# A change to a kernel

A Trainium2 kernel in raw Bass. Each change is traced through the code before it is run; then its result is given, and at the end why.

## The reference

~~~python
import numpy as np
import jax
import jax.numpy as jnp
def _softmax(x, axis=-1):
    return jax.nn.softmax(x, axis=axis)
def _gelu(x):
    return jax.nn.gelu(x, approximate=True)
def _silu(x):
    return jax.nn.silu(x)
def _sigmoid(x):
    return jax.nn.sigmoid(x)
def _layernorm(x, axis=-1, eps=1e-05):
    m = jnp.mean(x, axis=axis, keepdims=True)
    v = jnp.var(x, axis=axis, keepdims=True)
    return (x - m) / jnp.sqrt(v + eps)
def _scatter_add(tgt, idx, src, axis=0):
    return tgt.at[idx].add(src)
def _segment_sum(src, seg, n):
    return jax.ops.segment_sum(src, seg, n)
kernel_name = 'mk_adj_preln_d1_adj_r2_3937d6'
def setup_inputs(seed: int=0):
    np.random.seed(seed)
    _w = jnp.asarray
    def _rec_inputs():
        import jax
        import jax.numpy as jnp
        _gk = jax.random.key(seed)
        x = 7.22e-05 + 1 * jax.random.normal(jax.random.fold_in(_gk, 1), (8, 2048, 128), jnp.float32)
        _a = jax.random.bernoulli(jax.random.fold_in(_gk, 2), 0.000976562, (2048, 2048))
        _a = jnp.logical_or(_a, jnp.swapaxes(_a, -1, -2))
        _a = jnp.logical_or(_a, jnp.eye(2048, dtype=bool))
        _af = _a.astype(jnp.float32)
        _af = _af * jax.random.uniform(jax.random.fold_in(_gk, 3), (2048, 2048), jnp.float32, 0.05, 0.119748)
        adj = _af
        return (x, adj)
    x, adj = _rec_inputs()
    def _L0_gnn_setup():
        import jax, jax.numpy as jnp
        import numpy as np
        B, N, F_IN, F_OUT = (8, 2048, 128, 128)
        key = jax.random.key(seed)
        k1, k2, k3 = jax.random.split(key, 3)
        H = jax.random.normal(k1, (B, N, F_IN), dtype=jnp.float32)
        W = jax.random.normal(k2, (F_IN, F_OUT), dtype=jnp.float32) * (1.0 / np.sqrt(F_IN))
        A = jax.random.normal(k3, (N, N), dtype=jnp.float32) * (1.414 * np.sqrt(2.0 / (N + N)))
        return {'H': H, 'W': W, 'A': A}
    _L0_gnn_all = _L0_gnn_setup()
    _L0_gnn_in = {k: v for k, v in _L0_gnn_all.items() if k in ('W',)}
    del _L0_gnn_all
    return {'x': x, 'adj': adj, 'L0_gnn_W': _L0_gnn_in['W']}
def reference(x, adj, L0_gnn_W):
    import jax
    import jax.numpy as jnp
    def _L0_gnn_ref(H, W, A):
        import jax, jax.numpy as jnp
        import numpy as np
        B, N, F_IN, F_OUT = (8, 2048, 128, 128)
        HW = jnp.einsum('bnf,fo->bno', H, W)
        A_norm = jax.nn.relu((A + A.T) * 0.5)
        D = jnp.sum(A_norm, axis=1)
        D_safe = jnp.where(D > 0, D, 1.0)
        d_inv_sqrt = jnp.where(D > 0, D_safe ** (-0.5), 0.0)
        DAD = d_inv_sqrt[:, None] * A_norm * d_inv_sqrt[None, :]
        L_norm = jnp.eye(N, dtype=H.dtype) - DAD
        out = jnp.einsum('nm,bmo->bno', L_norm, HW)
        return jax.nn.relu(out)
    h = jnp.maximum(_layernorm(x, axis=-1), 0.0)
    x = x + _L0_gnn_ref(h, L0_gnn_W, adj)
    return x
_drawn_inputs = setup_inputs
def setup_inputs(seed=0):
    import zlib
    import numpy as np
    out = dict(_drawn_inputs(seed))
    spreads = {}
    factors = {}
    for name, (base, spread) in spreads.items():
        noise = np.random.default_rng([zlib.crc32(name.encode()), seed]).standard_normal(out[name].shape)
        drawn = base * np.exp(spread * noise) if base else spread * noise
        out[name] = jnp.asarray(drawn.astype(out[name].dtype))
    for name, factor in factors.items():
        out[name] = (out[name] * factor).astype(out[name].dtype)
    return out
~~~

## The kernel

This version passes the check below. Parts that the changes do not touch are left out, as marked.

~~~python
from contextlib import ExitStack
import concourse.bass as bass
from concourse import mybir
from concourse.alu_op_type import AluOpType as ALU
F32 = mybir.dt.float32
F16 = mybir.dt.float16
U32 = mybir.dt.uint32
ACT = mybir.ActivationFunctionType
AX_X = mybir.AxisListType.X
P = 128
GRP = 4
WIDE = GRP * P
EPS = 1e-5
H_SCALE = 2.0 ** 10
W_SCALE = 2.0 ** 10
G_SCALE = 2.0 ** -16
L_EXP = 11
DVE_MIRRORS = [(1, 3), (1, 3), (1, 3), (1, 3), (1, 3), (1, 3)]
LN_BATCH = 2
LN_SLOTS = 4
LN_OPS = 5
LN_RING = 3
STAT_AHEAD = 11
LN_STEP = 1
SPARES = 2
LEAD = 6
PAIR = 2
IDLE_TURNS = (6, 8)
W_AT = (7, 10)
ADD_AT = (9, 12)
STORE_AT = (11, 14)
FIRST_W_AT = (3, 6)
FORM_AT = (1, 3, 5)
FORM_HI = (2, 4, 6)
FORM_LO = (3, 5, 7)
FORM_OUT = (5, 7, 9)
CHAIN_HI = (3, 4, 5)
CHAIN_LO = (4, 5, 6)
PAIR_AT = (4, 5)
SUM_AT = (2, 5, 6)
W_PART_AT = ((4, 3), (6, 3), (7, 4), (8, 4))
ACCS = 6
SUMS = 3
POOL_UNITS = (4, 6)
EARLY_LO = {6: [4, 5]}
DSV_AT = (9, 12)
LATE_H = -0.5
H_EARLY = [-8, -7, -6, -6, -5, -5, LATE_H, LATE_H]
FORM_SLOTS = 4
PLAIN_ACCS = 4
def gnn_layer(nc, x, adj, w, out):
    B, N, F = x.shape
    T = N // P
    G = T // GRP
    QUARTERS = B // PAIR
    UNITS = T // PAIR
    HALF = T // 2
    PLAIN = QUARTERS * G // 2
    SLOTS = T * PLAIN
    PLAIN_TILES = PLAIN * PAIR
    TILES = 2 * PLAIN_TILES
    STEPS = T * G // 2
    PIECES = G * T
    T3_FROM = PIECES - HALF
    ORDER = [1, 2, 6, 3, 5, 7, 4]
    PARTS = QUARTERS * len(ORDER)
    assert (QUARTERS, F, w.shape[1]) == (4, P, P)
    RSTD_SCALE = H_SCALE * F ** 0.5
# ... lines 69 to 72 left out
    def by_dve(s, k):
        p = pairs.index(s)
        return sum(len(ks) for ks in DVE_MIRRORS[:p]) + DVE_MIRRORS[p].index(k) + 1
    def by_act(s, k):
        p = pairs.index(s)
        return sum(GRP - len(ks) for ks in DVE_MIRRORS[:p]) + [c for c in range(GRP) if c not in DVE_MIRRORS[p]].index(k) + 1
    mirrors_at = {s: [p for p in pairs if done[p] == s] for s in range(len(steps))}
    FRONT = len(steps)
    x_step = [0, 0, 0, 0, 1, 1, 2, 2]
    stat_slot = [-10, -10, -10, -10, -9, -9, -8, -8]
    h_slot = H_EARLY
    h_slot += [13, 15, 18, 20, 23, 25, 28, 31]
    h_slot += [T * 2 + 1 + 4 * k for k in range(UNITS)] + [T * 4 + 1 + 4 * k for k in range(UNITS)]
    stat_slot += [max(h_slot[UNITS + k - k % LN_BATCH] - STAT_AHEAD, 0) + k % LN_BATCH for k in range(3 * UNITS)]
    pair_slot = {stat_slot[u]: u // LN_BATCH for u in range(UNITS + LN_BATCH - 1, QUARTERS * UNITS, LN_BATCH)}
    form_slot = [33 + 10 * i for i in range(HALF)]
    first_pair_slot = [T * (PLAIN - 1) + 2, T * (PLAIN - 1) + 7]
    h_at, stat_at = {}, {}
    for u in range(QUARTERS * UNITS):
        h_at.setdefault(h_slot[u], []).append(u)
        stat_at.setdefault(stat_slot[u], []).append(u)
    assert [u for slot in sorted(h_at) for u in h_at[slot]] == list(range(QUARTERS * UNITS))
    assert [u for slot in sorted(stat_at) for u in stat_at[slot]] == list(range(QUARTERS * UNITS))
    def tile_of(e):
        if e < PLAIN_TILES:
            s, b = e // PAIR, e % PAIR
            return PAIR * (s // 2) + b, s % 2
        q, c = (e - PLAIN_TILES) // 4, (e - PLAIN_TILES) % 4
        b, j = [(0, 0), (0, 1), (1, 1), (1, 0)][c]
        return PAIR * q + b, 2 + j
# ... lines 103 to 106 left out
    t_forms = nc.dram_tensor("t_forms", (3, HALF, P, 2 * WIDE), F16, kind="Internal").ap()
    with ExitStack() as ctx:
        def sb(name, shape, dt=F32):
            return ctx.enter_context(nc.sbuf_tensor(name, shape, dt))
        def sem(name):
            return ctx.enter_context(nc.semaphore(name))
        S = sb("S", [P, T, N])
        L16 = S[:].bitcast(F16)
        hbuf = sb("hbuf", [P, QUARTERS * UNITS, 2, WIDE], F16)
# ... lines 116 to 138 left out
        ps = ctx.enter_context(nc.psum_tensor("ps", [P, 8, WIDE], F32))
        p1_v, w_u = (work[:, i, :] for i in (2, 3))
        pair_buf = work[:, 0:2, :]
        def summed(q, k):
            return ps[:, part_bank(q, k), :]
        T_BANK, XN_BANK = 4, 5
        def x_buf(u, b0=0, b1=GRP):
            home = hbuf[:, u + 2 * UNITS if u < 2 * UNITS else u].rearrange("p c w -> p (c w)").bitcast(F32)
            return home[:, b0 * P:b1 * P]
        def xn_buf(u, b0=0, b1=GRP):
            return x_buf(u, b0, b1) if u < UNITS else ps[:, XN_BANK, b0 * P:b1 * P]
        def piece_of(t):
            if t < STEPS:
                return t % T, t // T
            if t >= T3_FROM:
                return t - T3_FROM, 3
            i, r = (t - STEPS) // 3, (t - STEPS) % 3
            return [(i, 2), (i + HALF, 2), (i + HALF, 3)][r]
        def upper(t):
            mt, g = piece_of(t)
            return L16[:, mt, (2 * g + 1) * WIDE:(2 * g + 2) * WIDE]
        def l_hi(t):
            return spare[:, t, :] if t < SPARES else upper(t - SPARES)
        def l_lo(t):
            mt, g = piece_of(t)
            return L16[:, mt, 2 * g * WIDE:(2 * g + 1) * WIDE]
        def s_piece(t):
            mt, g = piece_of(t)
            return S[:, mt, g * WIDE:(g + 1) * WIDE]
        def chain_of(name, i):
            return T3_FROM + i if name == "T3" else STEPS + 3 * i + ["B11", "B21", "B22"].index(name)
        def back_lo(f, i):
            return l_lo([T, 0, T + HALF][f] + i)
        def back_hi(f, i):
            if f == 2 and i >= HALF - SPARES:
                return upper(HALF + i)
            return upper([T, 0, T + HALF][f] + i)
        def b_operand(k, i):
            if k in (4, 5, 6):
                f = {5: 0, 6: 1, 4: 2}[k]
                return back_hi(f, i), back_lo(f, i)
            t = chain_of({1: "B11", 2: "B21", 3: "B22", 7: "T3"}[k], i)
            return l_hi(t), l_lo(t)
# ... lines 182 to 193 left out
        def a_operand(q, k, i):
            if k in (1, 2, 4):
                at = {1: 0, 2: 2, 4: 3}[k] * P
                return [hbuf[:, q * UNITS + i, part, at:at + P] for part in range(2)]
            a, c = {7: (0, 0), 5: (0, 1), 3: (1, 0), 6: (1, 1)}[k]
            return [a_home(q, a, part, i // 2)[:, i % 2, c * P:(c + 1) * P] for part in range(2)]
# ... lines 200 to 259 left out
        rstd_ready = sem("rstd_ready")
        xn2_ready = sem("xn2_ready")
        sum_ready = sem("sum_ready")
        prod_scaled = sem("prod_scaled")
        def wait_x(eng, u):
            if u < 2 * UNITS:
                eng.wait_ge(x_in[u], 16 * PAIR)
            else:
                eng.wait_ge(x2_in[u % 4], 16 * PAIR * ((u - 2 * UNITS) // 4 + 1))
        def wait_xn(eng, u):
            if u < UNITS:
                eng.wait_ge(xn_ready, u + 1)
            else:
                eng.wait_ge(xn2_ready, u - UNITS + 1)
        def wait_h_lo(eng, count):
            first, last = POOL_UNITS
            if first < count <= last:
                eng.wait_ge(h_lo_pool, count - first)
            else:
                eng.wait_ge(h_lo_ready, count if count <= first else count - (last - first))
        def acc_bank(e):
            if e < PLAIN_TILES:
                return e % PLAIN_ACCS
            q, c = (e - PLAIN_TILES) // 4, (e - PLAIN_TILES) % 4
            return part_bank(q, [2, 3, 7, 4][c])
        def part_at(q, k):
            return len(ORDER) * q + ORDER.index(k)
        def part_bank(q, k):
            return part_at(q, k) % ACCS
        def wait_sum(eng, e):
            if e < PLAIN_TILES:
                eng.wait_ge(acc_done, e + 1)
            else:
                q, c = (e - PLAIN_TILES) // 4, (e - PLAIN_TILES) % 4
                eng.wait_ge([c11_ready, c12_ready, c22_ready, c21_ready][c], q + 1)
        def wait_spilled(eng):
            for s in t_out:
                eng.wait_ge(s, 16 * 3 * HALF // FORM_SLOTS)
        def pair_in(r):
            q, k = r // len(ORDER), r % len(ORDER)
            if k < 2:
                return q * (UNITS // 2) + 2 + k
            return (q + 1) * (UNITS // 2) + PAIR_AT.index(k) if k in PAIR_AT and q + 1 < QUARTERS else None
        def w_at(r, i):
            q, k = r // len(ORDER), r % len(ORDER)
            if r == 0 and i in FIRST_W_AT:
                return [PLAIN_TILES - 2 + FIRST_W_AT.index(i)]
            if r == PARTS - 1 and i == HALF - 1:
                return [TILES - 2]
            tiles = [PLAIN_TILES + 4 * q + W_PART_AT.index((k, i))] if (k, i) in W_PART_AT else []
            if q and (k + len(ORDER), i) in W_PART_AT:
                tiles.append(PLAIN_TILES + 4 * (q - 1) + W_PART_AT.index((k + len(ORDER), i)))
            return tiles
        def taken_in(r):
            q, k = r // len(ORDER), r % len(ORDER)
            e = PLAIN_TILES + 4 * q
            if r == 1:
                return [e - 2, e - 1]
            if r == PARTS - 1:
                return [e + 1]
            return [e] if k == 5 else [e - 3 + k] if q and k < 3 else []
        def dsv_slot(e):
            g = tile_of(e)[1]
            return g % 2, g + 1
        block = ctx.enter_context(nc.Block())
        @block.sync
        def _(sp):
            def load_x(u):
                done = x_in[u] if u < 2 * UNITS else x2_in[u % 4]
                for i in range(PAIR):
                    sp.dma_start(x_buf(u, PAIR * i, PAIR * (i + 1)).rearrange("p (b f) -> p b f", b=PAIR),
                                 x_v[u // UNITS, u % UNITS, i]).then_inc(done, 16)
            def load_sums(e):
                b, g = tile_of(e)
                sp.dma_start(sums[:, e % SUMS, :].rearrange("p (i f) -> p i f", i=GRP),
                             x_rows[b, g]).then_inc(sums_in[e % SUMS], 16)
            def store_sums(e):
                b, g = tile_of(e)
                sp.wait_ge(sum_ready, e + 1)
                sp.dma_start(out_rows[b, g],
                             sums[:, e % SUMS, :].rearrange("p (i f) -> p i f", i=GRP)).then_inc(out_done[e % SUMS], 16)
            def load_adj(i, j):
                whole = (i, j) != steps[-1]
                for k0, done in [(0, adj_in[i][j])] if whole else [(0, adj_in[i][j]), (GRP // 2, adj_half)]:
                    k1 = GRP if whole else k0 + GRP // 2
                    sp.dma_start(S[:, GRP * i + k0:GRP * i + k1, j * WIDE:(j + 1) * WIDE],
                                 adj_v[i][:, k0:k1, j * WIDE:(j + 1) * WIDE]).then_inc(done, 16)
            sp.dma_start(w_raw, w).then_inc(w_in, 16)
            for s, (i, j) in enumerate(steps):
                load_adj(i, j)
                if i < j:
                    load_adj(j, i)
                for u in range(UNITS):
                    if x_step[u] == s:
                        load_x(u)
            for u in range(UNITS, 2 * UNITS):
                load_x(u)
            for e in range(SUMS):
                load_sums(e)
            def reload_x(k):
                sp.wait_ge(h_hi_ready, k + 1)
                wait_h_lo(sp, k + 1)
                if k >= 4:
                    sp.wait_ge(x2_in[k % 4], 16 * PAIR * (k // 4))
                load_x(2 * UNITS + k)
            def spill_form(n):
                sp.wait_ge(t_hi_ready, n + 1)
                sp.wait_ge(t_lo_ready, n + 1)
                sp.dma_start(t_forms[n % 3, n // 3], form16[:, n % FORM_SLOTS, :]).then_inc(t_out[n % FORM_SLOTS], 16)
            def reload_form(f):
                wait_spilled(sp)
                mt, g = piece_of([T, 0, T + HALF][f])
                lo, hi = slice(2 * g * WIDE, (2 * g + 1) * WIDE), slice((2 * g + 1) * WIDE, (2 * g + 2) * WIDE)
                back = t_forms[f].rearrange("i p (h c) -> h p i c", h=2)
                own = HALF - SPARES if f == 2 else HALF
                sp.dma_start(L16[:, mt:mt + own, hi], back[0, :, 0:own]).then_inc(t_in[f], 16)
                if own < HALF:
                    sp.dma_start(L16[:, T - SPARES:T, WIDE:2 * WIDE], back[0, :, own:HALF]).then_inc(t_in[f], 16)
                sp.dma_start(L16[:, mt:mt + HALF, lo], back[1]).then_inc(t_in[f], 16)
            def result(e):
                store_sums(e)
                if e + SUMS < TILES:
                    sp.wait_ge(out_done[e % SUMS], 16 * (e // SUMS + 1))
                    load_sums(e + SUMS)
            for k in range(UNITS):
                reload_x(k)
            for tau in range(SLOTS):
# ... lines 387 to 391 left out
                for i in range(HALF):
                    for f in range(3):
                        if form_slot[i] + FORM_OUT[f] == tau:
                            spill_form(3 * i + f)
            sp.wait_ge(acc_done, PLAIN_TILES - PAIR)
            reload_form(1)
            sp.wait_ge(acc_done, PLAIN_TILES)
# ... lines 399 to 405 left out
        def _(pool):
            nc.gpsimd.memset(ident[:], 0.0).then_inc(ident_zero, 1)
            nc.gpsimd.memset(mhalf[:], -0.5).then_inc(ident_zero, 1)
            pool.wait_ge(ident_zero, 2)
            nc.gpsimd.affine_select(out=ident[:], in_=ident[:], compare_op=ALU.not_equal, fill=1.0, base=0,
                                    pattern=[[-1, P]], channel_multiplier=1).then_inc(ident_ready, 1)
            def normalise(first):
                k = first // LN_BATCH
                slot = first % LN_SLOTS
                neg_mean, v, y, t = (lnt[:, k % LN_RING, i, :] for i in range(4))
                mean_e, m2_e, mean_o, m2_o = (stats[:, slot:slot + LN_BATCH, :, i].rearrange("p u b -> p (u b)")
                                              for i in (1, 2, 4, 5))
                at = LN_OPS * k
                pool.wait_ge(stats_ready, first + LN_BATCH)
                if first >= UNITS + LN_RING * LN_BATCH:
                    pool.wait_ge(xn2_ready, first - (LN_RING - 1) * LN_BATCH - UNITS)
                nc.gpsimd.tensor_tensor(t, mean_e, mean_o, ALU.subtract).then_inc(ln_halves, 1)
                nc.gpsimd.tensor_tensor(neg_mean, mean_e, mean_o, ALU.add).then_inc(ln_halves, 1)
                nc.gpsimd.tensor_tensor(v, m2_e, m2_o, ALU.add).then_inc(ln_halves, 1)
                pool.wait_ge(ln_halves, 6 * k + 1)
                nc.gpsimd.tensor_tensor(t, t, t, ALU.mult).then_inc(ln_halves, 1)
                pool.wait_ge(ln_halves, 6 * k + 2)
                nc.gpsimd.tensor_scalar(neg_mean, neg_mean, -0.5, 0.0, ALU.mult, ALU.add).then_inc(ln_halves, 1)
                pool.wait_ge(ln_halves, 6 * k + 4)
                nc.gpsimd.tensor_scalar(t, t, 0.25 * F, EPS * F, ALU.mult, ALU.add).then_inc(ln_halves, 1)
                pool.wait_ge(ln_halves, 6 * k + 6)
                nc.gpsimd.tensor_tensor(v, v, t, ALU.add).then_inc(ln_v_ready, 1)
                pool.wait_ge(ln_v_ready, k + 1)
                nc.gpsimd.tensor_tensor(y, v, mhalf[:], ALU.pow).then_inc(ln_chain, 1)
                pool.wait_ge(ln_chain, at + 1)
                nc.gpsimd.tensor_tensor(t, v, y, ALU.mult).then_inc(ln_chain, 1)
                pool.wait_ge(ln_chain, at + 2)
                nc.gpsimd.tensor_tensor(t, t, y, ALU.mult).then_inc(ln_chain, 1)
                pool.wait_ge(ln_chain, at + 3)
                nc.gpsimd.tensor_scalar(t, t, -0.5 * RSTD_SCALE, 1.5 * RSTD_SCALE, ALU.mult, ALU.add).then_inc(ln_chain, 1)
                pool.wait_ge(ln_chain, at + 4)
                nc.gpsimd.tensor_tensor(y, y, t, ALU.mult).then_inc(ln_chain, 1)
                pool.wait_ge(ln_chain, at + 5)
                if first >= UNITS:
                    nc.gpsimd.tensor_tensor(neg_mean, neg_mean, y, ALU.mult).then_inc(rstd_ready, 1)
                    return
                for u in range(first, first + LN_BATCH):
                    for b in range(GRP):
                        c = (u - first) * GRP + b
                        last = nc.gpsimd.tensor_scalar(xn_buf(u, b, b + 1), x_buf(u, b, b + 1), neg_mean[:, c:c + 1],
                                                       y[:, c:c + 1], ALU.add, ALU.mult)
                    last.then_inc(xn_raw if POOL_UNITS[0] <= u < POOL_UNITS[1] else xn_ready, 1)
                    if not POOL_UNITS[0] <= u < POOL_UNITS[1]:
                        continue
                    pool.wait_ge(xn_raw, u - POOL_UNITS[0] + 1)
                    nc.gpsimd.tensor_scalar(xn_buf(u), xn_buf(u), 0.0, None, ALU.max).then_inc(xn_ready, 1)
            def scale_rows(g):
                if g >= 2:
                    pool.wait_ge(prod_taken, PLAIN_TILES - PAIR * (4 - g) + PAIR)
                nc.gpsimd.tensor_tensor(
                    dsv[:, g % 2, :].rearrange("p (i f) -> p i f", i=GRP),
                    svec[:].unsqueeze(1).to_broadcast([P, GRP, P]),
                    dpos[:, GRP * g:GRP * (g + 1)].unsqueeze(2).to_broadcast([P, GRP, P]),
                    ALU.mult).then_inc(dsv_ready, 1)
            def add_x(e):
                pool.wait_ge(prod_taken, e + 1)
                pool.wait_ge(sums_in[e % SUMS], 16 * (e // SUMS + 1))
                nc.gpsimd.tensor_tensor(sums[:, e % SUMS, :], res[:, e % 2, :], sums[:, e % SUMS, :],
                                        ALU.add).then_inc(sum_ready, 1)
            def split_h_lo(u):
                pool.wait_ge(h_hi_ready, u + 1)
                nc.gpsimd.tensor_tensor(hbuf[:, u, 1, :], xn_buf(u), hbuf[:, u, 0, :], ALU.subtract).then_inc(h_lo_pool, 1)
            for u in range(0, UNITS, LN_BATCH):
                normalise(u)
                for v in EARLY_LO.get(u, []):
                    split_h_lo(v)
            for tau in range(SLOTS):
                if tau in DSV_AT:
                    if tau == DSV_AT[0]:
                        pool.wait_ge(d_ready, 2)
                    scale_rows(DSV_AT.index(tau))
                if tau - LN_STEP in pair_slot:
# ... lines 483 to 491 left out
        def _(act):
            act.wait_ge(ident_ready, 1)
            nc.scalar.activation(gmax[:, 3:4], ident[:, 0:1], ACT.Sqrt)
            def relu_s(s, k):
                i, j = steps[s]
                n = GRP * j + k
                act.wait_ge(a_added, GRP * s + k + 1)
                piece = S[:, n, i * WIDE:(i + 1) * WIDE]
                nc.scalar.activation(piece, piece, ACT.Relu, accum_out=deg_part[:, n, i:i + 1]).then_inc(s_ready, 1)
            def take_mirror(s, k):
                i, j = steps[s]
                r = GRP * i + k
                act.wait_ge(m_turned, GRP * pairs.index(s) + k + 1)
                nc.scalar.activation(S[:, r, j * WIDE:(j + 1) * WIDE], ps[:, 4 + k, :], ACT.Copy,
                                     accum_out=deg_part[:, r, j:j + 1]).then_inc(m_taken_act, 1)
            def normalise(u):
                k = u // LN_BATCH
                neg_mean, y = (lnt[:, k % LN_RING, i, :] for i in (0, 2))
                act.wait_ge(rstd_ready, k - UNITS // LN_BATCH + 1)
                if u > UNITS:
                    wait_h_lo(act, u)
                for b in range(GRP):
                    c = u % LN_BATCH * GRP + b
                    last = nc.scalar.activation(xn_buf(u, b, b + 1), x_buf(u, b, b + 1), ACT.Relu,
                                                bias=neg_mean[:, c:c + 1], scale=y[:, c:c + 1])
                last.then_inc(xn2_ready, 1)
            def split_h_hi(u):
                wait_xn(act, u)
                nc.scalar.activation(hbuf[:, u, 0, :], xn_buf(u), ACT.Relu).then_inc(h_hi_ready, 1)
            def split_l_hi(t):
                if t >= SPARES:
                    act.wait_ge(l_lo_ready, t - SPARES + 1)
                mt, g = piece_of(t)
                if mt // GRP == g:
                    act.wait_ge(s_diag, mt + 1)
                if t >= T3_FROM:
                    act.wait_ge(t3_ready, t - T3_FROM + 1)
                    nc.scalar.activation(l_hi(t), s_piece(t), ACT.Copy).then_inc(l_hi_ready, 1)
                else:
                    nc.scalar.activation(l_hi(t), s_piece(t), ACT.Copy, scale=dneg[:, mt:mt + 1]).then_inc(l_hi_ready, 1)
            def scale_b12(i):
                b12 = s_piece(chain_of("T3", i))
                nc.scalar.activation(b12, b12, ACT.Copy, scale=dneg[:, i:i + 1]).then_inc(b12_ready, 1)
            def split_t_hi(n):
                act.wait_ge(t_ready, n + 1)
                if n >= FORM_SLOTS:
                    act.wait_ge(t_out[n % FORM_SLOTS], 16 * (n // FORM_SLOTS))
                nc.scalar.activation(form16[:, n % FORM_SLOTS, 0:WIDE], ps[:, T_BANK, :], ACT.Copy).then_inc(t_hi_ready, 1)
            def split_pair_hi(n):
                q, p = n // (UNITS // 2), n % (UNITS // 2)
                act.wait_ge(s_chain, 5 * (n + 1))
                if q:
                    act.wait_ge(part_done, part_at(q - 1, 3) + 1)
                else:
                    act.wait_ge(acc_done, PLAIN_TILES - PAIR)
                for a in range(2):
                    last = nc.scalar.activation(a_home(q, a, 0, p), pair_buf[:, :, 2 * a * P:2 * (a + 1) * P], ACT.Copy)
                last.then_inc(s_hi_ready, 1)
            def copy_p1(q):
                act.wait_ge(part_done, len(ORDER) * q + 1)
                if q:
                    act.wait_ge(c22_ready, q)
                else:
                    wait_spilled(act)
                nc.scalar.activation(p1_v, summed(q, 1), ACT.Copy).then_inc(p1_copied, 1)
            def split_g_hi(e):
                wait_sum(act, e)
                if e >= 2:
                    act.wait_ge(prod_done, e - 1)
                nc.scalar.activation(g16[:, e % 2, 0, :], ps[:, acc_bank(e), :], ACT.Copy,
                                     scale=G_SCALE).then_inc(g_hi_ready, 1)
            for s in range(len(steps)):
                for k in range(GRP):
                    relu_s(s, k)
                    for p in mirrors_at[s]:
                        if k not in DVE_MIRRORS[pairs.index(p)]:
                            take_mirror(p, k)
                for u in h_at.get(s - FRONT, []):
                    split_h_hi(u)
            act.wait_ge(deg_safe, 1)
            nc.scalar.activation(deg[:, 1, :], dsafe[:], ACT.Sqrt).then_inc(deg_root, 1)
            for u in h_at.get(LATE_H, []):
                split_h_hi(u)
            act.wait_ge(d_ready, 1)
            for t in range(LEAD):
                split_l_hi(t)
            for tau in range(SLOTS):
                s = tau // T
                if s and tau % T < PAIR:
                    split_g_hi(PAIR * (s - 1) + tau % T)
                if tau + LEAD < STEPS:
                    split_l_hi(tau + LEAD)
                for u in h_at.get(tau, []):
                    if u >= UNITS:
                        normalise(u)
                    split_h_hi(u)
                for i in range(HALF):
                    if form_slot[i] == tau:
                        scale_b12(i)
                    for f in range(3):
                        if form_slot[i] + FORM_HI[f] == tau:
# ... lines 593 to 617 left out
        def _(dve):
            def statistics(u):
                wait_x(dve, u)
                if u >= LN_SLOTS:
                    dve.wait_ge(ln_v_ready, (u - LN_SLOTS) // LN_BATCH + 1)
                for b in range(GRP):
                    last = nc.vector.bn_stats(stats[:, u % LN_SLOTS, b, :], x_buf(u, b, b + 1))
                last.then_inc(stats_ready, 1)
            def split_h_lo(u):
                dve.wait_ge(h_hi_ready, u + 1)
                nc.vector.scalar_tensor_tensor(hbuf[:, u, 1, :], xn_buf(u), 0.0, hbuf[:, u, 0, :], ALU.max,
                                               ALU.subtract).then_inc(h_lo_ready, 1)
            def add_transposed(s, k):
                i, j = steps[s]
                dve.wait_ge(a_turned, GRP * s + (k + 1 if i < j else GRP))
                piece = S[:, GRP * j + k, i * WIDE:(i + 1) * WIDE]
                nc.vector.tensor_tensor(piece, ps[:, k, :], piece, ALU.add).then_inc(a_added, 1)
            def take_mirror(s, k):
                i, j = steps[s]
                r = GRP * i + k
                dve.wait_ge(m_turned, GRP * pairs.index(s) + k + 1)
                nc.vector.tensor_scalar(S[:, r, j * WIDE:(j + 1) * WIDE], ps[:, 4 + k, :], 0.0, None, ALU.max, ALU.add,
                                        accum_out=deg_part[:, r, j:j + 1]).then_inc(m_taken_dve, 1)
            def take_diag(mt):
                d = S[:, mt, mt * P:(mt + 1) * P]
                nc.vector.scalar_tensor_tensor(d, ident[:], dminus[:, mt:mt + 1], d, ALU.mult, ALU.add).then_inc(s_diag, 1)
            def split_l_lo(t):
                dve.wait_ge(l_hi_ready, t + 1)
                if t >= T3_FROM:
                    nc.vector.tensor_tensor(l_lo(t), s_piece(t), l_hi(t), ALU.subtract).then_inc(l_lo_ready, 1)
                else:
                    mt = piece_of(t)[0]
                    nc.vector.scalar_tensor_tensor(l_lo(t), s_piece(t), dneg[:, mt:mt + 1], l_hi(t), ALU.mult,
                                                   ALU.subtract).then_inc(l_lo_ready, 1)
# ... lines 652 to 664 left out
            def third_form(i):
                mt = i + HALF
                dve.wait_ge(t_ready, 3 * i + 1)
                b12 = s_piece(chain_of("T3", i))
                nc.vector.scalar_tensor_tensor(b12, s_piece(chain_of("B22", i)), dneg[:, mt:mt + 1], b12, ALU.mult,
                                               ALU.subtract).then_inc(t3_ready, 1)
            def split_t_lo(n):
                dve.wait_ge(t_hi_ready, n + 1)
                nc.vector.tensor_tensor(form16[:, n % FORM_SLOTS, WIDE:2 * WIDE], ps[:, T_BANK, :],
                                        form16[:, n % FORM_SLOTS, 0:WIDE], ALU.subtract).then_inc(t_lo_ready, 1)
            def combine_pair(n):
                q, p = n // (UNITS // 2), n % (UNITS // 2)
                u = q * UNITS + 2 * p
                wait_h_lo(dve, UNITS * QUARTERS)
                if n:
                    dve.wait_ge(s_lo_ready, n)
                else:
                    wait_spilled(dve)
                nc.vector.tensor_tensor(pair_buf, hbuf[:, u:u + 2, 0, :], hbuf[:, u:u + 2, 1, :], ALU.add).then_inc(s_chain, 1)
                a11, a21, a12, a22 = (pair_buf[:, :, i * P:(i + 1) * P] for i in range(4))
                s3, s1, s4, s2 = a11, a21, a12, a22
# ... lines 686 to 693 left out
            def split_pair_lo(n):
                q, p = n // (UNITS // 2), n % (UNITS // 2)
                dve.wait_ge(s_hi_ready, n + 1)
                for a in range(2):
                    last = nc.vector.tensor_tensor(a_home(q, a, 1, p), pair_buf[:, :, 2 * a * P:2 * (a + 1) * P],
                                                   a_home(q, a, 0, p), ALU.subtract)
                last.then_inc(s_lo_ready, 1)
            def sum_c11(q):
                dve.wait_ge(p1_copied, q + 1)
                dve.wait_ge(part_done, part_at(q, 2) + 1)
                nc.vector.tensor_tensor(summed(q, 2), summed(q, 2), p1_v, ALU.add).then_inc(c11_ready, 1)
            def sum_w(q):
                dve.wait_ge(part_done, part_at(q, 6) + 1)
                if q:
                    dve.wait_ge(c21_ready, q)
                nc.vector.tensor_tensor(w_u, summed(q, 6), p1_v, ALU.add).then_inc(w_ready, 1)
            def sum_c12(q):
                dve.wait_ge(part_done, part_at(q, 5) + 1)
                dve.wait_ge(w_ready, q + 1)
                nc.vector.tensor_tensor(p1_v, summed(q, 5), w_u, ALU.add).then_inc(v_ready, 1)
                dve.wait_ge(v_ready, q + 1)
                nc.vector.tensor_tensor(summed(q, 3), summed(q, 3), p1_v, ALU.add).then_inc(c12_ready, 1)
            def sum_c22(q):
                dve.wait_ge(part_done, part_at(q, 7) + 1)
                nc.vector.tensor_tensor(w_u, summed(q, 7), w_u, ALU.add).then_inc(u_ready, 1)
                dve.wait_ge(u_ready, q + 1)
                nc.vector.tensor_tensor(summed(q, 7), summed(q, 7), p1_v, ALU.add).then_inc(c22_ready, 1)
            def sum_c21(q):
                dve.wait_ge(part_done, len(ORDER) * (q + 1))
                dve.wait_ge(u_ready, q + 1)
                nc.vector.tensor_tensor(summed(q, 4), summed(q, 4), w_u, ALU.add).then_inc(c21_ready, 1)
            def split_g_lo(e):
                dve.wait_ge(g_hi_ready, e + 1)
                nc.vector.scalar_tensor_tensor(g16[:, e % 2, 1, :], ps[:, acc_bank(e), :], G_SCALE, g16[:, e % 2, 0, :],
                                               ALU.mult, ALU.subtract).then_inc(g_lo_ready, 1)
            def take_product(e):
                dve.wait_ge(prod_done, e + 1)
                slot, count = dsv_slot(e)
                dve.wait_ge(dsv_ready, count)
                if e >= 2:
                    dve.wait_ge(sum_ready, e - 1)
                nc.vector.scalar_tensor_tensor(res[:, e % 2, :], ps[:, 6 + e % 2, :], 0.0, dsv[:, slot, :],
                                               ALU.max, ALU.mult).then_inc(prod_taken, 1)
            def finish_product(e):
                dve.wait_ge(prod_done, e + 1)
                slot, count = dsv_slot(e)
                dve.wait_ge(dsv_ready, count)
                dve.wait_ge(sum_ready, e)
                dve.wait_ge(sums_in[e % SUMS], 16 * (e // SUMS + 1))
                prod = ps[:, 6 + e % 2, :]
                nc.vector.tensor_tensor(prod, prod, dsv[:, slot, :], ALU.mult).then_inc(prod_scaled, 1)
                dve.wait_ge(prod_scaled, e - PLAIN_TILES + 1)
                nc.vector.scalar_tensor_tensor(sums[:, e % SUMS, :], prod, 0.0, sums[:, e % SUMS, :], ALU.max,
                                               ALU.add).then_inc(sum_ready, 1)
# ... lines 748 to 750 left out
            dve.wait_ge(w_summed, 1)
            nc.vector.tensor_scalar(w_sum, ps[:, 6, 0:P], 1e-30, None, ALU.max).then_inc(w_chain, 1)
            dve.wait_ge(w_chain, 3)
            nc.vector.tensor_scalar(w_sum.bitcast(U32), w_sum.bitcast(U32), 0x7F800000, None,
# ... lines 755 to 791 left out
            dve.wait_ge(max_turned, 1)
            nc.vector.reduce_max(top, ps[:, 4, 0:P], AX_X).then_inc(deg_chain, 1)
            dve.wait_ge(deg_chain, 4)
            nc.vector.tensor_tensor(t, t, y, ALU.mult).then_inc(deg_chain, 1)
# ... lines 796 to 806 left out
            nc.vector.tensor_scalar(dpos[:], y, unscale, 2.0 ** (64 - L_EXP), ALU.mult, ALU.mult).then_inc(d_ready, 1)
            dve.wait_ge(d_ready, 1)
            for tau in range(SLOTS):
                s = tau // T
                if tau == 0:
                    for t in range(LEAD):
                        if t == 4:
                            split_h_lo(6)
                            split_h_lo(7)
                        take_diag(t + 1)
                        split_l_lo(t)
                    nc.vector.tensor_scalar(npos[:], dneg[:], -1.0, None, ALU.mult).then_inc(d_ready, 1)
                if s and tau % T < PAIR:
                    split_g_lo(PAIR * (s - 1) + tau % T)
                if tau + LEAD < STEPS:
# ... lines 822 to 831 left out
                for i in range(HALF):
# ... lines 833 to 835 left out
                    for f in range(3):
                        if form_slot[i] + FORM_AT[f] == tau:
                            if i == 0 and f == 0:
                                dve.wait_ge(d_ready, 3)
                            if f == 0:
                                take_diag(HALF + i)
                                dve.wait_ge(s_diag, HALF + i + 1)
                            form_t(3 * i + f)
                            if f == 0:
# ... lines 845 to 888 left out
        def _(pe):
            pe.wait_ge(w_chain, 2)
            nc.tensor.matmul(ps[:, 6, 0:P], ones, w_abs, start=True, stop=True).then_inc(w_summed, 1)
            pe.wait_ge(ident_ready, 1)
            def turn_adj(s, k):
                i, j = steps[s]
                n = GRP * j + k
                if s:
                    pe.wait_ge(a_added, GRP * (s - 1) + k + 1)
                for q in range(GRP):
                    last = nc.tensor.transpose(ps[:, k, q * P:(q + 1) * P], S[:, GRP * i + q, n * P:(n + 1) * P], ident[:])
                last.then_inc(a_turned, 1)
            def turn_last(s):
                i, j = steps[s]
                for q in range(GRP):
                    if q == GRP // 2:
                        pe.wait_ge(adj_half, 16)
                    for k in range(GRP):
# ... lines 907 to 910 left out
                        if q == GRP - 1:
                            last.then_inc(a_turned, 1)
            def turn_mirror(s, k):
                i, j = steps[s]
                r, p = GRP * i + k, pairs.index(s)
                if p:
                    if k in DVE_MIRRORS[p - 1]:
                        pe.wait_ge(m_taken_dve, by_dve(pairs[p - 1], k))
                    else:
                        pe.wait_ge(m_taken_act, by_act(pairs[p - 1], k))
                for q in range(GRP):
                    last = nc.tensor.transpose(ps[:, 4 + k, q * P:(q + 1) * P], S[:, GRP * j + q, r * P:(r + 1) * P], ident[:])
                last.then_inc(m_turned, 1)
            for s, (i, j) in enumerate(steps):
                pe.wait_ge(adj_in[i][j], 16)
# ... lines 926 to 936 left out
            def keep_busy(bank, turns):
                for i in range(turns):
                    nc.tensor.matmul(ps[:, bank, :], hbuf[:, 0, 0, 0:P], hbuf[:, 0, 0, :], start=True, stop=True)
            pe.wait_ge(m_taken_dve, sum(len(ks) for ks in DVE_MIRRORS))
            pe.wait_ge(h_hi_ready, 1)
            keep_busy(7, IDLE_TURNS[0])
            pe.wait_ge(max_ready, 1)
            nc.tensor.transpose(ps[:, 4, 0:P], gmax[:, 0:1].to_broadcast([P, P]), ident[:]).then_inc(max_turned, 1)
            keep_busy(7, IDLE_TURNS[1])
            def products(s, mt):
                q, g = s // 2, s % 2
                u, t = q * UNITS + mt % UNITS, g * T + mt
                if s < 2:
                    pe.wait_ge(l_hi_ready, t + 1)
                if s % 2 == 0 and mt < UNITS:
                    wait_h_lo(pe, u + 1)
                for b in range(PAIR):
                    e = PAIR * s + b
                    if mt == 0 and e >= PLAIN_ACCS:
                        pe.wait_ge(g_lo_ready, e - PLAIN_ACCS + 1)
                    acc, at = ps[:, acc_bank(e), :], (mt // UNITS * PAIR + b) * P
                    nc.tensor.matmul(acc, hbuf[:, u, 0, at:at + P], l_hi(t), start=(mt == 0), stop=False)
                    nc.tensor.matmul(acc, hbuf[:, u, 1, at:at + P], l_hi(t), start=False, stop=False)
                if s < 2:
                    pe.wait_ge(l_lo_ready, t + 1)
                for b in range(PAIR):
                    acc, at = ps[:, acc_bank(PAIR * s + b), :], (mt // UNITS * PAIR + b) * P
                    last = nc.tensor.matmul(acc, hbuf[:, u, 0, at:at + P], l_lo(t), start=False, stop=(mt == T - 1))
                    if mt == T - 1:
                        last.then_inc(acc_done, 1)
            def part(q, k, i):
                starts, ends = i == 0, i == HALF - 1
                a_hi, a_lo = a_operand(q, k, i)
                b_hi, b_lo = b_operand(k, i)
                acc = ps[:, part_bank(q, k), :]
                nc.tensor.matmul(acc, a_hi, b_hi, start=starts, stop=False)
                nc.tensor.matmul(acc, a_hi, b_lo, start=False, stop=False)
                last = nc.tensor.matmul(acc, a_lo, b_hi, start=False, stop=ends)
                if ends:
                    last.then_inc(part_done, 1)
            def wait_part(q, k):
                r = part_at(q, k)
                if r < PLAIN_ACCS:
                    pe.wait_ge(g_lo_ready, PLAIN_TILES - PLAIN_ACCS + r + 1)
                elif r == T_BANK:
                    pe.wait_ge(t_lo_ready, 3 * HALF)
                elif r == XN_BANK:
                    wait_h_lo(pe, UNITS * QUARTERS)
                else:
                    q0, k0 = (r - ACCS) // len(ORDER), ORDER[(r - ACCS) % len(ORDER)]
                    if k0 in (1, 6, 5):
                        pe.wait_ge({1: p1_copied, 6: w_ready, 5: v_ready}[k0], q0 + 1)
                    else:
                        pe.wait_ge(g_lo_ready, PLAIN_TILES + 4 * q0 + [2, 3, 7, 4].index(k0) + 1)
                if q == 0 and k in (4, 5, 6):
                    f = {5: 0, 6: 1, 4: 2}[k]
                    pe.wait_ge(t_in[f], 48 if f == 2 else 32)
                if q == 0 and k == 1:
                    pe.wait_ge(l_lo_ready, T3_FROM)
            def multiply_w(e):
                pe.wait_ge(g_lo_ready, e + 1)
                if e == 0:
                    pe.wait_ge(w_chain, 8)
                if e >= 2:
                    pe.wait_ge(prod_taken if e - 2 < PLAIN_TILES else sum_ready, e - 1)
                for i in range(GRP):
                    acc, cols = ps[:, 6 + e % 2, i * P:(i + 1) * P], slice(i * P, (i + 1) * P)
                    nc.tensor.matmul(acc, g16[:, e % 2, 0, cols], w16[:, 0, :], start=True, stop=False)
                    nc.tensor.matmul(acc, g16[:, e % 2, 0, cols], w16[:, 1, :], start=False, stop=False)
                    last = nc.tensor.matmul(acc, g16[:, e % 2, 1, cols], w16[:, 0, :], start=False, stop=True)
                last.then_inc(prod_done, 1)
            for s in range(PLAIN):
                for mt in range(T):
                    products(s, mt)
                    if s and mt in W_AT:
                        multiply_w(PAIR * (s - 1) + W_AT.index(mt))
            for r in range(PARTS):
                q, k = r // len(ORDER), r % len(ORDER)
                wait_part(q, ORDER[k])
                for i in range(HALF):
                    if ORDER[k] in (3, 5, 6, 7) and i % 2 == 0:
                        pe.wait_ge(s_lo_ready, UNITS // 2 * q + i // 2 + 1)
# ... lines 1019 to 1024 left out
_INS = ["x", "adj", "L0_gnn_W"]
def kernel(**inputs):
# ... lines 1027 to 1032 left out
    for name in _INS:
        a = _np.ascontiguousarray(inputs[name])
        arrays[f"in_{name}_dram"] = a
        args.append(nc.dram_tensor(f"in_{name}_dram", a.shape, _mybir.dt.from_np(a.dtype), kind="ExternalInput").ap())
    x = arrays["in_x_dram"]
    out = nc.dram_tensor("out_0_dram", x.shape, _mybir.dt.from_np(x.dtype), kind="ExternalOutput").ap()
# ... lines 1039 to 1042 left out
~~~

## The check

Each version is built for the chip and then run in the instruction-level simulator with its race detector on. The run must end, and the outputs must be finite and agree with the reference within bounds. A version can fail by a data race, a semaphore race, a deadlock, NaN or inf, wrong values, a read of memory that it has not written, or a refusal by the build. The simulator fills memory that was never written with NaN and refuses most reads of bytes that still belong to an earlier tile. The race detector takes semaphore waits and drains, with what follows from them, as order. Queue order serves between TensorE's matmuls and transposes, except in the row-tile case below; on another engine it does not order a compute instruction's write after an earlier compute instruction's read, whatever the distance. It also counts as data races, when nothing orders them, two engines on one PSUM bank and 32-partition quadrant, reads included; two matmuls from different row tiles of one tiling mode into one bank and quadrant; and two Pool instructions in which different Q7 cores both read or both write the same 16 partitions, the cores being counted from each operand's start partition. A wait on an engine's compute instruction covers its earlier compute instructions. Most reads of SBUF or PSUM bytes last written under another tensor's name are refused, padding included.

## Change 1, to the kernel above

~~~diff
--- before.py
+++ after.py
@@ -42,10 +42,11 @@
 ACCS = 6
 SUMS = 3
 POOL_UNITS = (4, 6)
+EARLY = 6
+LATE_H = (8, 10)
 EARLY_LO = {6: [4, 5]}
 DSV_AT = (9, 12)
-LATE_H = -0.5
-H_EARLY = [-8, -7, -6, -6, -5, -5, LATE_H, LATE_H]
+H_EARLY = [-8, -7, -6, -6, -5, -5]
 FORM_SLOTS = 4
 PLAIN_ACCS = 4
 def gnn_layer(nc, x, adj, w, out):
@@ -78,13 +79,13 @@
         return sum(GRP - len(ks) for ks in DVE_MIRRORS[:p]) + [c for c in range(GRP) if c not in DVE_MIRRORS[p]].index(k) + 1
     mirrors_at = {s: [p for p in pairs if done[p] == s] for s in range(len(steps))}
     FRONT = len(steps)
-    x_step = [0, 0, 0, 0, 1, 1, 2, 2]
-    stat_slot = [-10, -10, -10, -10, -9, -9, -8, -8]
-    h_slot = H_EARLY
+    x_step = [0, 0, 0, 0, 1, 1]
+    stat_slot = [-10, -10, -10, -10, -9, -9, 0, 1]
+    h_slot = H_EARLY + list(LATE_H)
     h_slot += [13, 15, 18, 20, 23, 25, 28, 31]
     h_slot += [T * 2 + 1 + 4 * k for k in range(UNITS)] + [T * 4 + 1 + 4 * k for k in range(UNITS)]
     stat_slot += [max(h_slot[UNITS + k - k % LN_BATCH] - STAT_AHEAD, 0) + k % LN_BATCH for k in range(3 * UNITS)]
-    pair_slot = {stat_slot[u]: u // LN_BATCH for u in range(UNITS + LN_BATCH - 1, QUARTERS * UNITS, LN_BATCH)}
+    pair_slot = {stat_slot[u]: u // LN_BATCH for u in range(EARLY + LN_BATCH - 1, QUARTERS * UNITS, LN_BATCH)}
     form_slot = [33 + 10 * i for i in range(HALF)]
     first_pair_slot = [T * (PLAIN - 1) + 2, T * (PLAIN - 1) + 7]
     h_at, stat_at = {}, {}
@@ -146,10 +147,11 @@
             home = hbuf[:, u + 2 * UNITS if u < 2 * UNITS else u].rearrange("p c w -> p (c w)").bitcast(F32)
             return home[:, b0 * P:b1 * P]
         def xn_buf(u, b0=0, b1=GRP):
-            return x_buf(u, b0, b1) if u < UNITS else ps[:, XN_BANK, b0 * P:b1 * P]
+            return x_buf(u, b0, b1) if u < EARLY else ps[:, XN_BANK, b0 * P:b1 * P]
+        row_tiles = list(range(EARLY)) + list(range(UNITS, UNITS + EARLY)) + [m for m in range(T) if m % UNITS >= EARLY]
         def piece_of(t):
             if t < STEPS:
-                return t % T, t // T
+                return row_tiles[t % T], t // T
             if t >= T3_FROM:
                 return t - T3_FROM, 3
             i, r = (t - STEPS) // 3, (t - STEPS) % 3
@@ -167,12 +169,15 @@
             return S[:, mt, g * WIDE:(g + 1) * WIDE]
         def chain_of(name, i):
             return T3_FROM + i if name == "T3" else STEPS + 3 * i + ["B11", "B21", "B22"].index(name)
+        back_at = [(0, 1), (0, 0), (HALF, 1)]
         def back_lo(f, i):
-            return l_lo([T, 0, T + HALF][f] + i)
+            mt, g = back_at[f]
+            return L16[:, mt + i, 2 * g * WIDE:(2 * g + 1) * WIDE]
         def back_hi(f, i):
+            mt, g = back_at[f]
             if f == 2 and i >= HALF - SPARES:
-                return upper(HALF + i)
-            return upper([T, 0, T + HALF][f] + i)
+                g = 0
+            return L16[:, mt + i, (2 * g + 1) * WIDE:(2 * g + 2) * WIDE]
         def b_operand(k, i):
             if k in (4, 5, 6):
                 f = {5: 0, 6: 1, 4: 2}[k]
@@ -267,10 +272,10 @@
             else:
                 eng.wait_ge(x2_in[u % 4], 16 * PAIR * ((u - 2 * UNITS) // 4 + 1))
         def wait_xn(eng, u):
-            if u < UNITS:
+            if u < EARLY:
                 eng.wait_ge(xn_ready, u + 1)
             else:
-                eng.wait_ge(xn2_ready, u - UNITS + 1)
+                eng.wait_ge(xn2_ready, u - EARLY + 1)
         def wait_h_lo(eng, count):
             first, last = POOL_UNITS
             if first < count <= last:
@@ -349,10 +354,10 @@
                 load_adj(i, j)
                 if i < j:
                     load_adj(j, i)
-                for u in range(UNITS):
+                for u in range(EARLY):
                     if x_step[u] == s:
                         load_x(u)
-            for u in range(UNITS, 2 * UNITS):
+            for u in range(EARLY, 2 * UNITS):
                 load_x(u)
             for e in range(SUMS):
                 load_sums(e)
@@ -368,7 +373,7 @@
                 sp.dma_start(t_forms[n % 3, n // 3], form16[:, n % FORM_SLOTS, :]).then_inc(t_out[n % FORM_SLOTS], 16)
             def reload_form(f):
                 wait_spilled(sp)
-                mt, g = piece_of([T, 0, T + HALF][f])
+                mt, g = back_at[f]
                 lo, hi = slice(2 * g * WIDE, (2 * g + 1) * WIDE), slice((2 * g + 1) * WIDE, (2 * g + 2) * WIDE)
                 back = t_forms[f].rearrange("i p (h c) -> h p i c", h=2)
                 own = HALF - SPARES if f == 2 else HALF
@@ -417,8 +422,8 @@
                                               for i in (1, 2, 4, 5))
                 at = LN_OPS * k
                 pool.wait_ge(stats_ready, first + LN_BATCH)
-                if first >= UNITS + LN_RING * LN_BATCH:
-                    pool.wait_ge(xn2_ready, first - (LN_RING - 1) * LN_BATCH - UNITS)
+                if first >= EARLY + LN_RING * LN_BATCH:
+                    pool.wait_ge(xn2_ready, first - (LN_RING - 1) * LN_BATCH - EARLY)
                 nc.gpsimd.tensor_tensor(t, mean_e, mean_o, ALU.subtract).then_inc(ln_halves, 1)
                 nc.gpsimd.tensor_tensor(neg_mean, mean_e, mean_o, ALU.add).then_inc(ln_halves, 1)
                 nc.gpsimd.tensor_tensor(v, m2_e, m2_o, ALU.add).then_inc(ln_halves, 1)
@@ -441,7 +446,7 @@
                 pool.wait_ge(ln_chain, at + 4)
                 nc.gpsimd.tensor_tensor(y, y, t, ALU.mult).then_inc(ln_chain, 1)
                 pool.wait_ge(ln_chain, at + 5)
-                if first >= UNITS:
+                if first >= EARLY:
                     nc.gpsimd.tensor_tensor(neg_mean, neg_mean, y, ALU.mult).then_inc(rstd_ready, 1)
                     return
                 for u in range(first, first + LN_BATCH):
@@ -470,7 +475,7 @@
             def split_h_lo(u):
                 pool.wait_ge(h_hi_ready, u + 1)
                 nc.gpsimd.tensor_tensor(hbuf[:, u, 1, :], xn_buf(u), hbuf[:, u, 0, :], ALU.subtract).then_inc(h_lo_pool, 1)
-            for u in range(0, UNITS, LN_BATCH):
+            for u in range(0, EARLY, LN_BATCH):
                 normalise(u)
                 for v in EARLY_LO.get(u, []):
                     split_h_lo(v)
@@ -507,8 +512,8 @@
             def normalise(u):
                 k = u // LN_BATCH
                 neg_mean, y = (lnt[:, k % LN_RING, i, :] for i in (0, 2))
-                act.wait_ge(rstd_ready, k - UNITS // LN_BATCH + 1)
-                if u > UNITS:
+                act.wait_ge(rstd_ready, k - EARLY // LN_BATCH + 1)
+                if u > EARLY:
                     wait_h_lo(act, u)
                 for b in range(GRP):
                     c = u % LN_BATCH * GRP + b
@@ -570,8 +575,6 @@
                     split_h_hi(u)
             act.wait_ge(deg_safe, 1)
             nc.scalar.activation(deg[:, 1, :], dsafe[:], ACT.Sqrt).then_inc(deg_root, 1)
-            for u in h_at.get(LATE_H, []):
-                split_h_hi(u)
             act.wait_ge(d_ready, 1)
             for t in range(LEAD):
                 split_l_hi(t)
@@ -582,8 +585,7 @@
                 if tau + LEAD < STEPS:
                     split_l_hi(tau + LEAD)
                 for u in h_at.get(tau, []):
-                    if u >= UNITS:
-                        normalise(u)
+                    normalise(u)
                     split_h_hi(u)
                 for i in range(HALF):
                     if form_slot[i] == tau:
@@ -810,9 +812,6 @@
                 s = tau // T
                 if tau == 0:
                     for t in range(LEAD):
-                        if t == 4:
-                            split_h_lo(6)
-                            split_h_lo(7)
                         take_diag(t + 1)
                         split_l_lo(t)
                     nc.vector.tensor_scalar(npos[:], dneg[:], -1.0, None, ALU.mult).then_inc(d_ready, 1)
@@ -943,26 +942,27 @@
             pe.wait_ge(max_ready, 1)
             nc.tensor.transpose(ps[:, 4, 0:P], gmax[:, 0:1].to_broadcast([P, P]), ident[:]).then_inc(max_turned, 1)
             keep_busy(7, IDLE_TURNS[1])
-            def products(s, mt):
+            def products(s, i):
                 q, g = s // 2, s % 2
-                u, t = q * UNITS + mt % UNITS, g * T + mt
+                mt, t = row_tiles[i], g * T + i
+                u = q * UNITS + mt % UNITS
                 if s < 2:
                     pe.wait_ge(l_hi_ready, t + 1)
                 if s % 2 == 0 and mt < UNITS:
                     wait_h_lo(pe, u + 1)
                 for b in range(PAIR):
                     e = PAIR * s + b
-                    if mt == 0 and e >= PLAIN_ACCS:
+                    if i == 0 and e >= PLAIN_ACCS:
                         pe.wait_ge(g_lo_ready, e - PLAIN_ACCS + 1)
                     acc, at = ps[:, acc_bank(e), :], (mt // UNITS * PAIR + b) * P
-                    nc.tensor.matmul(acc, hbuf[:, u, 0, at:at + P], l_hi(t), start=(mt == 0), stop=False)
+                    nc.tensor.matmul(acc, hbuf[:, u, 0, at:at + P], l_hi(t), start=(i == 0), stop=False)
                     nc.tensor.matmul(acc, hbuf[:, u, 1, at:at + P], l_hi(t), start=False, stop=False)
                 if s < 2:
                     pe.wait_ge(l_lo_ready, t + 1)
                 for b in range(PAIR):
                     acc, at = ps[:, acc_bank(PAIR * s + b), :], (mt // UNITS * PAIR + b) * P
-                    last = nc.tensor.matmul(acc, hbuf[:, u, 0, at:at + P], l_lo(t), start=False, stop=(mt == T - 1))
-                    if mt == T - 1:
+                    last = nc.tensor.matmul(acc, hbuf[:, u, 0, at:at + P], l_lo(t), start=False, stop=(i == T - 1))
+                    if i == T - 1:
                         last.then_inc(acc_done, 1)
             def part(q, k, i):
                 starts, ends = i == 0, i == HALF - 1
@@ -1006,10 +1006,10 @@
                     last = nc.tensor.matmul(acc, g16[:, e % 2, 1, cols], w16[:, 0, :], start=False, stop=True)
                 last.then_inc(prod_done, 1)
             for s in range(PLAIN):
-                for mt in range(T):
-                    products(s, mt)
-                    if s and mt in W_AT:
-                        multiply_w(PAIR * (s - 1) + W_AT.index(mt))
+                for i in range(T):
+                    products(s, i)
+                    if s and i in W_AT:
+                        multiply_w(PAIR * (s - 1) + W_AT.index(i))
             for r in range(PARTS):
                 q, k = r // len(ORDER), r % len(ORDER)
                 wait_part(q, ORDER[k])
~~~

### Trace

1. The hunks, in order.
 - Constants: `EARLY = 6` and `LATE_H = (8, 10)` are new, `H_EARLY` shrinks to six entries, and `EARLY_LO = {6: [4, 5]}` stays.
 - Schedules: `x_step`, `stat_slot`, `h_slot` and `pair_slot` move units 6 and 7 into the tau loop.
 - `xn_buf` uses PSUM bank 5 from unit 6 on. `row_tiles` permutes the row tiles in `piece_of`.
 - `back_at` replaces the chain indices in `back_lo`, `back_hi` and `reload_form`.
 - `wait_xn`: the split between `xn_ready` and `xn2_ready` moves from unit 8 to unit 6.
 - SP: units 6 and 7 are loaded after the adjacency.
 - Pool: ring wait, `rstd_ready` branch and front loop bound move to `EARLY`.
 - ACT: `normalise` waits change, the late h block goes, and every tau-loop unit is normalised.
 - DVE: `split_h_lo(6)` and `split_h_lo(7)` leave tau 0.
 - PE: `products` and its loop go through `row_tiles`.

2. Schedules. `h_slot` runs -8, -7, -6, -6, -5, -5, 8, 10, 13, 15, and stays ascending. `stat_slot` for units 8 and 9 is 13-11 = 2 and 3, after 0 and 1 for units 6 and 7. For units 10 and 11 it is 7 and 8. Both order asserts hold. `pair_slot` starts with u = 7, giving {1: 3, 3: 4, 8: 5, ...}, so Pool's normalise for first = 6 belongs to tau 2. Keys do not collide.

3. Bank 5. Is it free when ACT normalises unit 6 at tau 8? Its earlier use is the mirror of k = 1: PE transposes write it and DVE reads it, since every `DVE_MIRRORS` entry is (1, 3). ACT has passed `act.wait_ge(d_ready, 1)`, which DVE raises after those reads. Plain accumulators use banks 0 to 3, forms bank 4 and `keep_busy` bank 7. For unit 7, `wait_h_lo(act, 7)` means `h_lo_ready` >= 7 - 2 = 5, which is the lo split of unit 6 (after units 0 to 3). Unit 8 needs 6. Reuse of the bank is ordered by these waits.

4. The `lnt` ring. k = 3 (units 6 and 7) takes ring slot 0, last read by Pool's own `tensor_scalar` instructions for k = 0. Pool's later `ln_chain` waits for k = 1 and k = 2 cover those reads. For first = 12, k = 6 takes slot 0 again and waits `xn2_ready` >= 12-4-6 = 2, so both ACT units 6 and 7 have read it. For first = 14 the wait is 4, units 8 and 9 of k = 4. `rstd_ready` for k = 3 is 3-3+1 = 1, matching its first increment. The counts agree.

5. Row tiles. The order is 0..5, 8..13, 6, 7, 14, 15. Does the two-piece delay of `l_hi` still land where `back_hi` expects? `l_hi(32)` and `l_hi(33)` use `upper(30)` and `upper(31)`, which are row tiles 14 and 15 with g = 1. `reload_form(2)` leaves those alone: own = 6 covers rows 8..13 in g = 1, and the other two go to rows 14 and 15, columns `WIDE:2 * WIDE`, the upper half of g = 0. `back_hi(2, 6)` reads row 14 with g = 0, the same bytes. `back_at` (0, 1) and (0, 0) cover rows 0..7, as before. Starts and stops follow i, so each accumulator begins at i = 0 and ends at i = 15.

6. x homes. Unit 6 sits in `hbuf[:, 22]`. ACT reads it at tau 8, and `reload_x(6)` overwrites it only after `h_hi_ready` >= 7 and `wait_h_lo(sp, 7)`. That is ordered. SP simply remains longer in its `reload_x` loop, before any spill.

7. The lo halves of units 4 and 5. Who produces them? `wait_h_lo` sends counts 5 and 6 to `h_lo_pool`:
 `if first < count <= last: eng.wait_ge(h_lo_pool, count - first)` with (first, last) = (4, 6).
 The increment is in Pool's `split_h_lo`, `.then_inc(h_lo_pool, 1)`. Its printed call site is
 `for u in range(0, EARLY, LN_BATCH): normalise(u)` followed by `for v in EARLY_LO.get(u, []): split_h_lo(v)`.
 Before the change u ran 0, 2, 4, 6, and at u = 6 the lookup gave [4, 5], two increments. Now `range(0, 6, 2)` gives 0, 2, 4. `EARLY_LO.get` returns [] for all three, and the key 6 is never looked up there.

8. Could another place make these calls? DVE's `split_h_lo` increments `h_lo_ready`, a different semaphore. Its count formula for count > 6 subtracts the two Pool units, so DVE is expected to skip them. In Pool's tau loop, `if tau - LN_STEP in pair_slot` normalises first = 6 at tau 2, but its body is among the left-out lines, which the diff leaves unchanged. In the earlier kernel `pair_slot` began at units 8 and 9, and the front loop had already done [4, 5]. Unless tied to first = 6, a second pair of calls hidden there would have repeated that work in the old version; nothing printed points to one.

9. Consequence, by hand on PE. `products(0, 0)` to `products(0, 3)` wait for counts 1 to 4, met by `h_lo_ready` 1 to 4. `products(0, 4)` has mt = 4, u = 4, and calls `wait_h_lo(pe, 5)`: `h_lo_pool` >= 1. The value stays 0, so PE stops there and `acc_done` never rises. SP stops likewise in `reload_x(4)`, at `wait_h_lo(sp, 5)`. ACT's later `split_g_hi(0)` waits on `acc_done` >= 1. The output stores then have no sums ready, and the run cannot end.

10. Can something else fail earlier? Buffers keep their shapes, new slices are aligned fp16 halves, and ACT writing and reading PSUM in fp32 is legal by the Trainium skill's page "PSUM — Partial Sum Buffer". Reads of the lo half of `hbuf` units 4 and 5 sit behind the unmet wait, so unwritten bytes are not reached. Steps 3 to 6 found no unordered access.

11. Weighing. The permutation, the ring and bank 5 are closed by their waits. The missed key 6 in `EARLY_LO` leaves `h_lo_pool` at 0 on every schedule, with PE and SP both waiting on it. The forecast is a hang. The remaining doubt is the unprinted Pool tau body.

Verdict before the run: it deadlocks (chance of passing: 5 in 100).

### Result

The version deadlocked.

~~~text
DeadlockException: Deadlock detected!
simulate(): machine quiescent with 26 timeline(s) still parked — deadlock:
  core 0 I-1084: parked on SemWait { wait: SyncWait { sync_type: semaphore, id: 172, ant_name: Some("acc_done"), wait_mode: sem_ge_imm, wait_value: Some(1), wait_reg: None }, receive_overhead_ns: 8 }
  core 0 I-123: parked on SemWait { wait: SyncWait { sync_type: semaphore, id: 167, ant_name: Some("h_lo_pool"), wait_mode: sem_ge_imm, wait_value: Some(1), wait_reg: None }, receive_overhead_ns: 0 }
  core 0 I-1911: parked on SemWait { wait: SyncWait { sync_type: semaphore, id: 173, ant_name: Some("g_hi_ready"), wait_mode: sem_ge_imm, wait_value: Some(1), wait_reg: None }, receive_overhead_ns: 7 }
[cut]
~~~

## Trying a fix

Step 7 found it. I-123's unmet `h_lo_pool` >= 1 is the wait for unit 4's missing split; I-1084 (`acc_done`) and I-1911 (`g_hi_ready`) are downstream, and the rest is cut. The repair keys `EARLY_LO` to 4, which the shortened loop visits.

~~~diff
--- before.py
+++ after.py
@@ -45,5 +45,5 @@
 EARLY = 6
 LATE_H = (8, 10)
-EARLY_LO = {6: [4, 5]}
+EARLY_LO = {4: [4, 5]}
 DSV_AT = (9, 12)
 H_EARLY = [-8, -7, -6, -6, -5, -5]
~~~

After `normalise(4)` Pool splits units 4 and 5, so `h_lo_pool` reaches 2. Its waits for `h_hi_ready` 5 and 6 need only ACT's front slots, whose `xn_ready` counts `normalise(4)` has already raised: no cycle. `normalise(6)` and bank 5 come later, as steps 3 and 4 trace. The remaining risk is the left-out DVE tau body, which must now likely split units 6 and 7 and take their statistics. Chance of passing: 86 in 100.

The patched version passed the check.

The run confirms that the new key supplies the missing increments and that the check finds no second fault behind the deadlock; the patched version was not run on a chip. The patch cures the fault and gives up nothing of the change. The forecast's "likely" about the DVE tau body was a guess at left-out lines, and the pass bears it out. Calling Pool's `split_h_lo` for units 4 and 5 just after the front loop would also do.

## Why change 1 failed

The deciding rule comes from the code: a `wait_ge` needs increments that some instruction makes. In the earlier passing kernel the dictionary was safe because `range(0, UNITS, LN_BATCH)` reached its key. A chip would hang too, since the Trainium skill's page "Debugging Trainium Hangs" names unsatisfiable semaphore waits as a cause; not run.

The trace in hindsight. The trace's forecast was right. Step 7 decided it, and step 9 followed the missing increments to two of the three waits that the message prints, those on `h_lo_pool` and `acc_done`.

Step 8 rested partly on left-out lines: Pool's tau body, and the guess that DVE skips units 4 and 5. The deadlock settles the first doubt, because no hidden call raised `h_lo_pool`. The patched version passes with the same `row_tiles`, bank 5 and `lnt` ring, which agrees with steps 3 to 6.

To carry over. When a change shortens a loop whose index is looked up in a schedule dictionary, check that every key is still visited, and count the increments left for each semaphore that those entries raise.
